# A change to a kernel

A Trainium2 kernel in raw Bass. Each change is traced through the code before it is run; then its result is given, and at the end why.

## The inputs

From the reference program:

~~~python
kernel_name = 'mk_prb_d2_jaxref_r8_466ff4'
~~~

The reference program's inputs, by name, type and shape:

~~~text
L0_attn_u: float32 [2, 1024, 256]
L0_attn_W_in: float32 [256, 1288]
L0_attn_conv_w: float32 [768, 4]
L0_attn_conv_b: float32 [768]
L0_attn_dt_bias: float32 [8]
L0_attn_A_log: float32 [8]
L0_attn_D_param: float32 [8]
L0_attn_norm_w: float32 [512]
L0_attn_W_out: float32 [512, 256]
L0_ffn_w_gate_up: float32 [2048, 256]
L0_ffn_w_proj: float32 [256, 1024]
L1_attn_W_qkv: float32 [768, 256]
L1_attn_b_qkv: float32 [768]
L1_attn_W_out: float32 [256, 256]
L1_attn_b_out: float32 [256]
L1_ffn_weight: float32 [256, 256]
L1_ffn_bias: float32 [256]
L1_ffn_ln_gamma: float32 [256]
L1_ffn_ln_beta: float32 [256]
~~~

## The kernel

This version passes the check below. Parts that the changes do not touch are left out, as marked.

~~~python
from contextlib import ExitStack
import concourse.bass as bass
from concourse import mybir
F32 = mybir.dt.float32
BF16 = mybir.dt.bfloat16
F16 = mybir.dt.float16
ALU = mybir.AluOpType
ACT = mybir.ActivationFunctionType
AX = mybir.AxisListType
P = 128
B, L, D = 2, 1024, 256
KD = D // P
SPAN = 512
SPANS = L // SPAN
TT = SPAN // P
NT = L // P
DI, DS, NH, HD, TAPS = 512, 128, 8, 64, 4
CONV = DI + 2 * DS
NXC, NZ = CONV // P, DI // P
FH = 1024
NJ = FH // P
GROUP = 64
AH, AD = 16, 16
HG = 4
GROUPS = AH // HG
VW = 32
BLOCKS = [(0, 0), (0, 1), (1, 0), (1, 1), (0, 2), (2, 0)]
KROWS = len(BLOCKS) * AD
MROWS = 3
NEG = -1.0e30
TILES = [
# ... lines 32 to 41 left out
NTILE = len(TILES)
PSET = [0, 1, 3, 2, 0, 1, 2, 0, 1]
UNITS2 = NTILE * HG
UNITS1 = NT * HG
AHEAD = 4
TURN_MAX = 31
STACKS = 3
def build(nc, u, W_in, conv_w, conv_b, dt_bias, A_log, D_param, norm_w, W_out0, w_gate_up, w_proj,
          W_qkv, b_qk, b_v, W_out1, b_out1, w_ffn, b_ffn, gamma, beta, out):
    with ExitStack() as ctx:
        def sb(name, shape, dt=F32):
            return ctx.enter_context(nc.sbuf_tensor(name, shape, dt))
        all_sems = []
        def sem(name):
            s = ctx.enter_context(nc.semaphore(name))
            all_sems.append(s)
            return s
# ... lines 59 to 62 left out
        wqkvT = sb("wqkvT", [P, KD, 3 * D])
        wo1T = sb("wo1T", [P, KD, D])
# ... lines 65 to 68 left out
        mask1 = sb("mask1", [P, L], BF16)
# ... lines 70 to 74 left out
        cb = sb("cb", [P, NXC])
        nw = sb("nw", [P, NZ])
        dpar = sb("dpar", [P, NZ])
        dtb = sb("dtb", [NH, 1])
        nega = sb("nega", [NH, 1])
        bqk = sb("bqk", [P, 4])
        bv = sb("bv", [P, D])
        bo = sb("bo", [P, D])
        gam = sb("gam", [P, KD])
        bet = sb("bet", [P, KD])
        x = sb("x", [P, NT, D])
        xn = sb("xn", [P, TT, D])
        xnT = sb("xnT", [P, KD, SPAN])
        xhi = sb("xhi", [P, KD, SPAN], F16)
        xlo = sb("xlo", [P, KD, SPAN], F16)
        arena_a = sb("arena_a", [P, 2 * NXC * (SPAN + 3) + NXC * SPAN])
        arena_b = sb("arena_b", [P, 8192])
        arena_c = sb("arena_c", [P, 4096])
        arena_d = sb("arena_d", [P, 4096])
        xs_mem = sb("xs_mem", [P, NXC * SPAN])
        zs_mem = sb("zs_mem", [P, NZ * SPAN])
# ... lines 96 to 102 left out
        yf = arena_b[:, 6144:8192].rearrange("p (i t) -> p i t", i=NZ)
        stacks = arena_b[:, :].bitcast(BF16)
        stacks3 = arena_d[:, :].bitcast(BF16)
        six = [stacks[:, 4096 * k:4096 * (k + 1)] for k in range(4)] + [stacks3[:, 0:4096], stacks3[:, 4096:8192]]
        qst = [six[2 * k].rearrange("p (h t) -> p h t", h=HG) for k in range(STACKS)]
        kst = [six[2 * k + 1].rearrange("p (h t) -> p h t", h=HG) for k in range(STACKS)]
        hparts = arena_c[:, :].bitcast(F16)
        hhi = hparts[:, 0:NJ * SPAN].rearrange("p (j t) -> p j t", j=NJ)
        hlo = hparts[:, NJ * SPAN:].rearrange("p (j t) -> p j t", j=NJ)
        vext = arena_c[:, :].rearrange("p (t h c) -> p t h c", t=NT, h=AH)
        xs = xs_mem[:, :].rearrange("p (i t) -> p i t", i=NXC)
        xg16 = xs_mem[:, 0:2048].bitcast(F16)
        xghi = xg16[:, 0:KD * L].rearrange("p (k t) -> p k t", k=KD)
# ... lines 116 to 124 left out
        xdt, xw, sdec = arena_d[:, 256:768], arena_d[:, 768:1280], arena_d[:, 1280:1792]
        state = arena_d[:, 1792:2816].rearrange("p (m e) -> p m e", m=2)
        yv = arena_d[:, 2816:3328].rearrange("p (i t) -> p i t", i=NZ)
        ysq = arena_d[:, 3328:3840].rearrange("p (i t) -> p i t", i=NZ)
        ysq2 = arena_d[:, 3840:4096].rearrange("p (i t) -> p i t", i=2)
        yacc = sb("yacc", [P, SPAN])
        junk = xn[:, :, :].rearrange("p t d -> p (t d)").bitcast(BF16).rearrange("p (a k) -> p a k", a=2)
        osb = hacc
        mx = sb("mx", [P, GROUPS, UNITS1])
        nm = sb("nm", [UNITS1, MROWS, P], BF16)
        nmr = sb("nmr", [UNITS1, 2, P])
        recd = sb("recd", [P, 16])
        dtv = arena_c[0:NH, 0:6 * SPAN].rearrange("h (a t) -> h a t", a=6)
# ... lines 138 to 145 left out
        mm = ctx.enter_context(nc.psum_tensor("mm", [P, 4, 512], F32))
        bank_t = ctx.enter_context(nc.psum_tensor("bank_t", [P, 512], F32))
        bank_g = ctx.enter_context(nc.psum_tensor("bank_g", [P, 512], F32))
        bank_y = ctx.enter_context(nc.psum_tensor("bank_y", [P, 512], F32))
        bank_s = ctx.enter_context(nc.psum_tensor("bank_s", [P, 512], F32))
        acum_d = nc.dram_tensor("acum_d", [NH, L], F32).ap()
        qk_d = nc.dram_tensor("qk_d", [3, 2 * D, L], BF16).ap()
# ... lines 153 to 160 left out
def setup_weights(nc, outer, m):
    g = type("Mem", (), m)
    with ExitStack() as ctx:
        def sem(name):
            return ctx.enter_context(nc.semaphore(name))
# ... lines 166 to 179 left out
        gscale = gs[:, 96:112].bitcast(BF16)
        fsum, fhalf, fneg = gs[:, 112:113], gs[:, 113:114], gs[:, 114:115]
        ones = g.ysq[:, 0, :]
        ld_gu, ld_small, ld_l1 = [sem(f"ld_gu{i}") for i in range(3)], sem("ld_small"), sem("ld_l1")
        cast_done, v, made, turned, copied, aexp_ready = (
            sem("cast_done"), sem("v"), sem("made"), sem("turned"), sem("copied"), sem("aexp_ready"))
        cleared = sem("cleared")
        with nc.Block() as block:
            @block.sync
            def _(sp):
                gu = g.w_gate_up.rearrange("(t p) d -> p t d", p=P)
                for half in range(2):
                    sp.dma_start(stage_gu[:, 8 * half:8 * half + 8, :], gu[:, 8 * half:8 * half + 8, :]).then_inc(ld_gu[half], 16)
                sp.dma_start(stage_p, g.w_proj.rearrange("(r p) h -> p r h", p=P)).then_inc(ld_gu[2], 16)
                sp.dma_start(st_f, g.w_ffn.rearrange("(k p) o -> p k o", p=P)).then_inc(ld_l1, 16)
                sp.dma_start(g.win[:, :, :], g.W_in.rearrange("(k p) n -> p k n", p=P)).then_inc(ld_small, 16)
                for dst, src in (
                    (g.wo0[:, :, :], g.W_out0.rearrange("(i p) n -> p i n", p=P)),
                    (g.wqkvT[:, :, :], g.W_qkv.rearrange("(k p) n -> p k n", p=P)),
                    (g.wo1T[:, :, :], g.W_out1.rearrange("(k p) n -> p k n", p=P)),
                    (g.cw[:, :, :].rearrange("p i w -> p (i w)"), g.conv_w),
                    (g.cb[:, :], g.conv_b),
                    (g.nw[:, :], g.norm_w),
                    (g.dpar[:, :], g.D_param),
                    (g.dtb[:, :], g.dt_bias),
                    (alog, g.A_log),
                    (g.bqk[:, :], g.b_qk),
                    (g.gam[:, :], g.gamma),
                    (g.bet[:, :], g.beta),
                    (g.bv[:, :], g.b_v.partition_broadcast(P)),
                    (g.bo[:, :], g.b_out1.partition_broadcast(P)),
                    (bf2, g.b_ffn.partition_broadcast(P)),
                ):
                    sp.dma_start(dst, src).then_inc(ld_small, 16)
            NSMALL = 16 * 16
            @block.gpsimd
            def _(pool):
                pool.memset(g.identf[:, :], 0.0).then_inc(cleared, 1)
                pool.memset(g.identb[:, :], 0.0).then_inc(cleared, 1)
                pool.memset(g.upper[:, :], 1.0).then_inc(cleared, 1)
                pool.memset(g.mask1[:, :], 0.0).then_inc(cleared, 1)
                pool.memset(g.restart[:, :], 1.0).then_inc(cleared, 1)
                pool.memset(g.mask2[:, :], 0.0).then_inc(cleared, 1)
                pool.memset(g.ones1[:, :], 1.0).then_inc(cleared, 1)
                pool.memset(g.mhalf[:, :], -0.5).then_inc(cleared, 1)
                pool.memset(ones, 1.0).then_inc(cleared, 1)
                pool.wait_ge(cleared, 9)
                for t in (g.identf, g.identb):
                    pool.affine_select(out=t[:, :], in_=t[:, :], compare_op=ALU.not_equal, fill=1.0, base=0,
                                       pattern=[[-1, P]], channel_multiplier=1).then_inc(made, 1)
                pool.affine_select(out=g.upper[:, :], in_=g.upper[:, :], compare_op=ALU.is_ge, fill=0.0, base=0,
                                   pattern=[[1, P]], channel_multiplier=-1).then_inc(made, 1)
                pool.affine_select(out=g.mask1[:, L - P:L], in_=g.mask1[:, L - P:L], compare_op=ALU.is_ge, fill=NEG,
                                   base=0, pattern=[[-1, P]], channel_multiplier=1).then_inc(made, 1)
                pool.affine_select(out=g.mask2[:, :], in_=g.mask2[:, :], compare_op=ALU.is_ge, fill=NEG, base=0,
                                   pattern=[[1, P]], channel_multiplier=-1).then_inc(made, 1)
                pool.memset(g.restart[:, :].rearrange("h (c t) -> h c t", t=P)[:, :, 0:1], 0.0).then_inc(made, 1)
            @block.scalar
            def _(act):
                for piece in range(3):
                    act.wait_ge(ld_gu[piece], 16)
                    if piece:
                        act.wait_ge(v, 11 * piece)
                    nc.scalar.copy(wb, stage[:, 2048 * piece:2048 * (piece + 1)].rearrange(
                        "p (g e) -> p g e", e=GROUP)).then_inc(cast_done, 1)
                act.wait_ge(ld_small, NSMALL)
                nc.scalar.activation(aexp, alog, ACT.Exp).then_inc(aexp_ready, 1)
            @block.vector
            def _(dve):
                for piece in range(3):
                    n = 11 * piece
                    dve.wait_ge(cast_done, piece + 1)
                    nc.vector.tensor_reduce(gsum, wb, AX.X, ALU.add, apply_absolute_value=True).then_inc(v, 1)
                    dve.wait_ge(v, n + 1)
                    nc.vector.tensor_scalar(gscale, gsum, 1.0 / GROUP, 1e-8, ALU.mult, ALU.max).then_inc(v, 1)
                    dve.wait_ge(v, n + 2)
                    nc.vector.tensor_scalar(th, gscale, 257.0 / 512.0, None, ALU.mult).then_inc(v, 1)
                    nc.vector.tensor_scalar(nth, gscale, -257.0 / 512.0, None, ALU.mult).then_inc(v, 1)
                    dve.wait_ge(v, n + 4)
                    wide = [P, 32, GROUP]
                    nc.vector.tensor_tensor(gt, wb, th.unsqueeze(2).broadcast_to(wide), ALU.is_gt).then_inc(v, 1)
                    nc.vector.tensor_tensor(lt, wb, nth.unsqueeze(2).broadcast_to(wide), ALU.is_lt).then_inc(v, 1)
                    dve.wait_ge(v, n + 6)
                    nc.vector.tensor_tensor(gt, gt, lt, ALU.subtract).then_inc(v, 1)
                    dve.wait_ge(v, n + 7)
                    nc.vector.tensor_tensor(lt, gt, gscale.unsqueeze(2).broadcast_to(wide), ALU.mult).then_inc(v, 1)
                    dve.wait_ge(v, n + 8)
                    nc.vector.tensor_tensor(gt, lt, wb, ALU.subtract).then_inc(v, 1)
                    dve.wait_ge(v, n + 9)
                    qv = quant[:, 2048 * piece:2048 * (piece + 1)].rearrange("p (g e) -> p g e", e=GROUP)
                    nc.vector.tensor_tensor(qv, wb, gt, ALU.add).then_inc(v, 1)
                    dve.wait_ge(v, n + 10)
                    nc.vector.tensor_copy(g.recd[:, 0:1], gsum[:, 0:1]).then_inc(v, 1)
                    dve.wait_ge(v, n + 11)
                dve.wait_ge(ld_l1, 16)
                nc.vector.tensor_reduce(fsum, st_f, AX.XY, ALU.add, apply_absolute_value=True).then_inc(v, 1)
                dve.wait_ge(turned, 1)
                nc.vector.tensor_scalar(fhalf, g.bank_s[:, 0:1], 0.5 / (D * D), 0.5e-5, ALU.mult, ALU.add).then_inc(v, 1)
                nc.vector.tensor_scalar(fneg, g.bank_s[:, 0:1], -0.5 / (D * D), -0.5e-5, ALU.mult, ALU.add).then_inc(v, 1)
                dve.wait_ge(v, 36)
                nc.vector.tensor_scalar(fgt, st_f, fhalf, None, ALU.is_gt).then_inc(v, 1)
                nc.vector.tensor_scalar(flt, st_f, fneg, None, ALU.is_lt).then_inc(v, 1)
                dve.wait_ge(v, 38)
                nc.vector.tensor_tensor(g.wfT[:, :, :], fgt, flt, ALU.subtract).then_inc(v, 1)
                dve.wait_ge(ld_small, NSMALL)
                for i in range(NZ):
                    nc.vector.tensor_scalar(g.wo0[:, i, :], g.wo0[:, i, :], g.nw[:, i:i + 1], None, ALU.mult).then_inc(v, 1)
                nc.vector.tensor_tensor(g.bo[:, :], g.bo[:, :], bf2, ALU.add).then_inc(v, 1)
                dve.wait_ge(aexp_ready, 1)
                nc.vector.tensor_scalar(g.nega[:, :], aexp, -1.0, None, ALU.mult).then_inc(v, 1)
                def bf(k):
                    return g.mm[:, k, :].bitcast(BF16)
                for t in range(4):
                    dve.wait_ge(turned, 2 + t)
                    src = bf(t).rearrange("p (t k h) -> p k t h", t=4, k=KD)
                    for k in range(KD):
                        nc.vector.tensor_copy(g.wguT[:, k, 512 * t:512 * (t + 1)].rearrange("p (t h) -> p t h", h=P),
                                              src[:, k, :, :]).then_inc(copied, 1)
                for r in range(2):
                    dve.wait_ge(turned, 6 + r)
                    nc.vector.tensor_copy(g.wpT[:, :, P * r:P * (r + 1)],
                                          bf(r).rearrange("p (j d) -> p j d", d=P)).then_inc(copied, 1)
            @block.tensor
            def _(pe):
                pe.wait_ge(cleared, 9)
                pe.wait_ge(v, 34)
                nc.tensor.matmul(g.bank_s[:, 0:1], ones, fsum, start=True, stop=True).then_inc(turned, 1)
                pe.wait_ge(made, 6)
                pe.wait_ge(v, 39)
                qgu = quant[:, 0:4096].rearrange("p (t k d) -> p t k d", t=16, k=KD)
                for t in range(4):
                    for tt in range(4):
                        for k in range(KD):
                            at = (tt * KD + k) * P
                            last = nc.tensor.transpose(g.mm[:, t, :].bitcast(BF16)[:, at:at + P],
                                                       qgu[:, 4 * t + tt, k, :], g.identb[:, :])
                    last.then_inc(turned, 1)
                qp = quant[:, 4096:6144].rearrange("p (r j h) -> p r j h", r=2, j=NJ)
                for r in range(2):
                    pe.wait_ge(copied, 2 * (r + 1))
                    for j in range(NJ):
                        last = nc.tensor.transpose(g.mm[:, r, :].bitcast(BF16)[:, j * P:(j + 1) * P],
                                                   qp[:, r, j, :], g.identb[:, :])
                    last.then_inc(turned, 1)
def one_sequence(nc, m):
    g = type("Mem", (), m)
    sem, b = g.sem, g.b
# ... lines 327 to 329 left out
    mm_full = sem("mm_full")
    act_read, dve_read = sem("act_read"), sem("dve_read")
    xnT_ready, xlo_ready = sem("xnT_ready"), sem("xlo_ready")
# ... lines 333 to 345 left out
    hsq_ready, hacc_ready = sem("hsq_ready"), sem("hacc_ready")
    ysq_ready, ysq2_ready, yacc_ready = sem("ysq_ready"), sem("ysq2_ready"), sem("yacc_ready")
    ss_full, ss_var, ss_rstd = sem("ss_full"), sem("ss_var"), sem("ss_rstd")
    x_attn, x_biased = sem("x_attn"), sem("x_biased")
    q32_ready, q1_ready, qr_ready, q2_ready, q3_ready, qk_stored = (
        sem("q32_ready"), sem("q1_ready"), sem("qr_ready"), sem("q2_ready"), sem("q3_ready"), [sem("qk_stored0"), sem("qk_stored1")])
    v_const = sem("v_const")
    xgf_ready, xghi_ready, xglo_ready = sem("xgf_ready"), sem("xghi_ready"), sem("xglo_ready")
    stack_ones = sem("stack_ones")
    stack_loaded = [sem(f"stack_loaded{k}") for k in range(STACKS)]
    m_loaded = [sem(f"m_loaded{k}") for k in range(STACKS)]
    p1_full, p1_max = sem("p1_full"), sem("p1_max")
    st_full, exp_done, pv_done = sem("st_full"), sem("exp_done"), sem("pv_done")
# ... lines 359 to 363 left out
    fin_full, fin_ready = sem("fin_full"), sem("fin_ready")
    ring = []
    for span in range(SPANS):
        ring += ["act"] * (KD + 1 + NXC + NZ) + ["act", "dve"] * NJ + ["dve"] * TT
    R0 = len(ring) // SPANS
    for span in range(SPANS):
        ring += ["act"] * KD + ["act"] * 4 + ["dve"] * TT
    R1 = KD + 4 + TT
    def reads(n, who):
        return ring[:n + 1].count(who)
    def ring_free(pe, n):
        if n >= 4:
            pe.wait_ge(act_read if ring[n - 4] == "act" else dve_read, reads(n - 4, ring[n - 4]))
    def h_made(hn):
        span, j = divmod(hn, NJ)
        return reads(span * R0 + KD + 1 + NXC + NZ + 2 * j + 1, "dve")
    LAYER0_DONE = reads(SPANS * R0 - 1, "dve")
    RING_DONE = reads(len(ring) - 1, "dve")
    turns = []
    for step in range(GROUPS + 1):
# ... lines 384 to 390 left out
    def pv_before(gr, T):
        def used(group, tile):
            return NTILE * group + (NTILE if tile == 2 else tile + 1)
        same = [t for t in range(T) if PSET[t] == PSET[T]]
        if same:
            return used(gr, same[-1])
        same = [t for t in range(NTILE) if PSET[t] == PSET[T]]
        return used(gr - 1, same[-1]) if gr else 0
    def max_units(step, n):
        if step >= GROUPS:
            return range(0)
        if step == 0:
            return range(UNITS1) if n == 0 else range(0)
        return range(AHEAD) if n == 0 else range(n + AHEAD - 1, min(n + AHEAD, UNITS1))
    xin = g.u[b].rearrange("(t p) d -> p t d", p=P)
    xout = g.out[b].rearrange("(t p) d -> p t d", p=P)
    bank_t, bank_g, bank_y, bank_s, mm = g.bank_t, g.bank_g, g.bank_y, g.bank_s, g.mm
    LN1 = NT
    with nc.Block() as block:
        @block.sync
        def _(sp):
            for half in range(SPANS):
                sp.dma_start(g.x[:, TT * half:TT * (half + 1), :], xin[:, TT * half:TT * (half + 1), :]).then_inc(x_loaded[half], 16)
            for s in range(SPANS):
                sp.wait_ge(acum_ready, s + 1)
                sp.dma_start(g.acum_d[:, SPAN * s:SPAN * (s + 1)], g.dtv[:, 5, :]).then_inc(acum_stored, 16)
                sp.wait_ge(acum_stored, 16 * (s + 1))
                for cc in range(TT):
                    c = TT * s + cc
                    if c >= 2:
                        sp.wait_ge(edec_ready, c - 1)
                        sp.wait_ge(wend_diff, c - 1)
                    sp.dma_start(g.bca[c % 2], g.acum_d[:, P * c:P * (c + 1)].partition_broadcast(P)).then_inc(
                        bca_loaded[c % 2], 16)
            for s in range(SPANS):
                for f in range(4):
                    n = 4 * s + f
                    rows, cols = slice(P * f, P * (f + 1)), slice(SPAN * s, SPAN * (s + 1))
                    for part, ready in enumerate((q1_ready, q2_ready, q3_ready)):
                        sp.wait_ge(ready, n + 1)
                        sp.dma_start(g.qk_d[part, rows, cols], qkp(g, n % 2, part)).then_inc(qk_stored[n % 2], 16)
            for k in range(2):
                sp.wait_ge(qk_stored[k], 16 * 3 * 2 * SPANS)
            def load_stacks(gr):
                k = gr % STACKS
                if gr == 0:
                    sp.wait_ge(dve_read, LAYER0_DONE)
                if gr >= STACKS:
                    sp.wait_ge(st_full, UNITS2 * (gr - STACKS + 1))
                for r, (pq, pk) in enumerate(BLOCKS):
                    rows = slice(AD * r, AD * (r + 1))
                    for dst, part, base in ((g.qst[k], pq, 0), (g.kst[k], pk, D)):
                        f0 = base + AD * HG * gr
                        sp.dma_start(dst[rows, :, :], g.qk_d[part, f0:f0 + AD * HG, :].rearrange(
                            "(h d) t -> d h t", d=AD)).then_inc(stack_loaded[k], 16)
            def store_max(gr):
                sp.wait_ge(m_split, 4 * (gr + 1))
                for r in range(MROWS):
                    dst = g.qst[gr % STACKS][KROWS + r:KROWS + r + 1, :, :].rearrange("o h (i q) -> o (h i) q", q=P)
                    sp.dma_start(dst, g.nm[:, r, :]).then_inc(m_loaded[gr % STACKS], 16)
            for gr in range(STACKS):
                load_stacks(gr)
            for gr in range(GROUPS):
                store_max(gr)
                if 1 <= gr and gr + STACKS - 1 < GROUPS:
                    load_stacks(gr + STACKS - 1)
            for t in range(NT):
                sp.wait_ge(fin_ready, t + 1)
                sp.dma_start(xout[:, t, :], g.x[:, t, :]).then_inc(x_out, 16)
            sp.wait_ge(x_out, 16 * NT)
# ... lines 461 to 463 left out
            def inverse_root(n, cols, src, dst, wait, done):
                pool.wait_ge(wait, n)
                nc.gpsimd.tensor_tensor(dst[:, cols], src[:, cols], g.mhalf[:, cols], ALU.pow).then_inc(done, 1)
# ... lines 467 to 514 left out
        def _(act):
            def ring_wait(n):
                act.wait_ge(mm_full, n + 1)
# ... lines 518 to 533 left out
            for s in range(SPANS):
# ... lines 535 to 553 left out
                for i in range(NXC):
                    ring_wait(n)
                    if s:
                        act.wait_ge(xs_ready, NXC * s)
                    nc.scalar.copy(g.raw[s % 2][:, i, 3:3 + SPAN], mm[:, n % 4, :]).then_inc(conv_first, 1)
                    nc.scalar.activation(g.cv[:, i, :], mm[:, n % 4, :], ACT.Identity, bias=g.cb[:, i:i + 1],
                                         scale=g.cw[:, i, 3:4]).then_inc(act_read, 1)
# ... lines 561 to 574 left out
                for cc in range(TT):
                    for j in (2 * cc, 2 * cc + 1):
                        hn = NJ * s + j
                        ring_wait(n)
                        if hn >= 2:
                            act.wait_ge(dve_read, h_made(hn - 2))
                        nc.scalar.activation(g.hsil[:, hn % 2, :], mm[:, n % 4, :], ACT.Silu).then_inc(act_read, 1)
                        n += 2
                        act.wait_ge(dve_read, h_made(hn))
                        if s and j == 0:
                            act.wait_ge(mm_full, s * R0)
                        nc.scalar.copy(g.hhi[:, j, :], g.h32[:, hn % 3, :]).then_inc(hhi_ready, 1)
                    if cc + 1 < TT:
                        decays(TT * s + cc + 1)
            for s in range(SPANS):
                n = SPANS * R0 + s * R1
                for k in range(KD):
                    ring_wait(n)
                    if s:
                        act.wait_ge(mm_full, SPANS * R0 + s * R1)
                    if s == 0 and k == 0:
                        act.wait_ge(y_full, NT)
                        act.wait_ge(cdec_ready, NT - 1)
                    nc.scalar.copy(g.xnT[:, k, :], mm[:, n % 4, :]).then_inc(xnT_ready, 1)
                    if s:
                        act.wait_ge(xglo_ready, KD * s)
                    nc.scalar.activation(g.xgf[:, k, :], mm[:, n % 4, :], ACT.Identity, bias=g.bet[:, k:k + 1],
                                         scale=g.gam[:, k:k + 1]).then_inc(act_read, 1)
                    n += 1
                    act.wait_ge(act_read, reads(n - 1, "act"))
                    nc.scalar.copy(g.xghi[:, k, SPAN * s:SPAN * (s + 1)], g.xgf[:, k, :]).then_inc(xghi_ready, 1)
                for f in range(4):
                    qn = 4 * s + f
# ... lines 608 to 614 left out
                    act.wait_ge(act_read, reads(n - 1, "act"))
                    nc.scalar.copy(qkp(g, qn % 2, 0), g.hsil[:, qn % 2, :]).then_inc(q1_ready, 1)
                    act.wait_ge(qr_ready, qn + 1)
                    nc.scalar.copy(qkp(g, qn % 2, 1), g.hsq[:, qn % 2, :]).then_inc(q2_ready, 1)
            def take_o(k):
                act.wait_ge(pv_done, NTILE * (k // 2) + (3, NTILE)[k % 2])
                if k:
                    act.wait_ge(bt_full, turns.index(("o", k - 1)) + 1)
                nc.scalar.copy(g.osb[:, :], bank_s[:, :]).then_inc(osb_ready, 1)
            for gr in range(GROUPS):
                for n in range(UNITS2):
                    T, h = divmod(n, HG)
                    unit = UNITS2 * gr + n
                    if gr and n == 2:
                        take_o(2 * gr - 1)
                    if n == 18:
                        take_o(2 * gr)
                    act.wait_ge(st_full, unit + 1)
                    if h == 0 and (before := pv_before(gr, T)):
                        act.wait_ge(pv_done, before)
# ... lines 635 to 644 left out
        def _(dve):
            def layer_norm(span_no, s):
# ... lines 647 to 654 left out
                cols = slice(TT * s, TT * (s + 1))
                nc.vector.tensor_scalar(g.veps[:, cols], g.mv[:, cols, 1], 1e-5, None, ALU.add).then_inc(ln_var, 1)
                dve.wait_ge(ln_rstd, span_no + 1)
                for i in range(TT):
                    t = TT * s + i
                    nc.vector.tensor_scalar(g.xn[:, i, :], g.x[:, t, :], g.mv[:, t, 0:1], g.rstd[:, t:t + 1],
                                            ALU.subtract, ALU.mult).then_inc(xn_ready, 1)
            wide_h = [P, NH, HD]
            for s in range(SPANS):
# ... lines 664 to 709 left out
                def end_decay(c):
                    dve.wait_ge(bca_loaded[c % 2], 16 * (c // 2 + 1))
                    if c:
                        dve.wait_ge(wend_exp, c)
                    nc.vector.tensor_tensor(g.wend[:, 0, :], g.bca[c % 2][:, :, P - 1], g.dtok[:, c % TT, 0:NH],
                                            ALU.subtract).then_inc(wend_diff, 1)
# ... lines 716 to 727 left out
                for cc in range(TT):
# ... lines 729 to 769 left out
                    for i in range(NZ):
                        nc.vector.scalar_tensor_tensor(
                            out=g.yv[:, i, :], in0=g.xs[:, i, P * cc:P * (cc + 1)], scalar=g.dpar[:, i:i + 1],
                            in1=bank_y[:, P * i:P * (i + 1)], op0=ALU.mult, op1=ALU.add).then_inc(yv_ready, 1)
                    dve.wait_ge(yv_ready, NZ * (c + 1))
                    if s and cc == 0:
                        dve.wait_ge(mm_full, s * R0)
                    nc.vector.tensor_tensor(g.yf[:, :, P * cc:P * (cc + 1)], g.yv[:, :, :],
                                            g.zs[:, :, P * cc:P * (cc + 1)], ALU.mult).then_inc(yf_ready, 1)
                dve.wait_ge(ss_full, s + 1)
                nc.vector.tensor_scalar(g.vss[:, 0:TT], bank_g[:, 0:TT], 1.0 / DI, 1e-5, ALU.mult, ALU.add).then_inc(ss_var, 1)
                nc.vector.tensor_scalar(g.vss[:, TT:2 * TT], bank_g[:, TT:2 * TT], 1.0 / FH, 1.1920929e-07, ALU.mult, ALU.add).then_inc(ss_var, 1)
                dve.wait_ge(ss_rstd, s + 1)
                for i in range(TT):
                    t, n = TT * s + i, (s + 1) * R0 - TT + i
                    dve.wait_ge(mm_full, n + 1)
                    nc.vector.scalar_tensor_tensor(out=g.x[:, t, :], in0=mm[:, n % 4, 0:D], scalar=g.rss[:, i:i + 1],
                                                   in1=g.x[:, t, :], op0=ALU.mult, op1=ALU.add).then_inc(x_attn, 1)
                    dve.wait_ge(x_attn, t + 1)
                    nc.vector.scalar_tensor_tensor(out=g.x[:, t, :], in0=mm[:, n % 4, D:2 * D], scalar=g.rss[:, TT + i:TT + i + 1],
                                                   in1=g.x[:, t, :], op0=ALU.mult, op1=ALU.add).then_inc(dve_read, 1)
            for s in range(SPANS):
                n = SPANS * R0 + s * R1
                dve.wait_ge(dve_read, LAYER0_DONE)
                if s:
                    dve.wait_ge(mm_full, n)
                layer_norm(SPANS + s, s)
                dve.wait_ge(xn_ready, TT * (SPANS + s + 1))
                xt = g.x[:, TT * s:TT * (s + 1), :]
                nc.vector.tensor_tensor(xt, xt, g.bo[:, :].unsqueeze(1).broadcast_to([P, TT, D]), ALU.add).then_inc(x_biased, 1)
                for k in range(KD):
                    dve.wait_ge(xghi_ready, KD * s + k + 1)
# ... lines 802 to 807 left out
                        dve.wait_ge(q3_ready, qn - 1)
                    nc.vector.tensor_tensor(g.hsq[:, qn % 2, :], g.hsil[:, qn % 2, :], qkp(g, qn % 2, 0), ALU.subtract).then_inc(qr_ready, 1)
                    dve.wait_ge(q2_ready, qn + 1)
                    if qn >= 2:
                        dve.wait_ge(qk_stored[qn % 2], 16 * 3 * (qn // 2))
                    nc.vector.tensor_tensor(qkp(g, qn % 2, 2), g.hsq[:, qn % 2, :], qkp(g, qn % 2, 1), ALU.subtract).then_inc(q3_ready, 1)
                dve.wait_ge(v_const, 1)
                for i in range(TT):
                    rn = n + KD + 4 + i
                    dve.wait_ge(mm_full, rn + 1)
                    nc.vector.tensor_tensor(g.vext[:, TT * s + i, :, 0:AD],
                                            mm[:, rn % 4, 0:D].rearrange("p (h d) -> p h d", d=AD),
                                            g.bv[:, :].rearrange("p (h d) -> p h d", d=AD), ALU.add).then_inc(dve_read, 1)
            def maximum(gr, v):
                h, i = divmod(v, NT)
                V, n = UNITS1 * gr + v, P * (i + 1)
                scores = mm[:, 2 * (V % 2):2 * (V % 2) + 2, :].rearrange("p a k -> p (a k)")[:, 0:n]
                dve.wait_ge(p1_full, V + 1)
                nc.vector.tensor_tensor_reduce(g.junk[:, V % 2, 0:n], scores, g.mask1[:, L - n:L], 1.0, NEG,
                                               ALU.add, ALU.max, g.mx[:, gr, v:v + 1]).then_inc(p1_max, 1)
            def split_max(gr):
                use = turns.index(("m", gr))
                dve.wait_ge(bt_full, use + 1)
                nc.vector.tensor_scalar(g.nmr[:, 0, :], bank_t[0:UNITS1, 0:P], -1.0, None, ALU.mult).then_inc(bt_read, 1)
                dve.wait_ge(bt_read, use + 1)
                if gr:
                    dve.wait_ge(m_loaded[(gr - 1) % STACKS], 16 * MROWS * ((gr - 1) // STACKS + 1))
                nc.vector.tensor_copy(g.nm[:, 0, :], g.nmr[:, 0, :]).then_inc(m_split, 1)
                dve.wait_ge(m_split, 4 * gr + 1)
                nc.vector.tensor_tensor(g.nmr[:, 1, :], g.nmr[:, 0, :], g.nm[:, 0, :], ALU.subtract).then_inc(m_split, 1)
                dve.wait_ge(m_split, 4 * gr + 2)
                nc.vector.tensor_copy(g.nm[:, 1, :], g.nmr[:, 1, :]).then_inc(m_split, 1)
                dve.wait_ge(m_split, 4 * gr + 3)
                nc.vector.tensor_tensor(g.nm[:, 2, :], g.nmr[:, 1, :], g.nm[:, 1, :], ALU.subtract).then_inc(m_split, 1)
            def normalise(k):
# ... lines 843 to 846 left out
                if k:
                    dve.wait_ge(bt_read, use)
                nc.vector.reciprocal(g.recd[:, :].rearrange("p (i h) -> p i h", h=HG), t4[:, :, :, AD]).then_inc(recd_ready, 1)
                dve.wait_ge(recd_ready, k + 1)
                dst = g.on[:, TT * c:TT * (c + 1), AD * HG * gr:AD * HG * (gr + 1)].rearrange("p i (h d) -> p i h d", d=AD)
# ... lines 852 to 873 left out
        def _(pe):
            def turn(out, src):
                rows = src.shape[0]
                return nc.tensor.transpose(out, src, g.identf[0:rows, 0:rows])
# ... lines 878 to 885 left out
            for s in range(SPANS):
# ... lines 887 to 890 left out
                def project(c0, cols):
                    ring_free(pe, n)
                    for k in range(KD):
                        last = nc.tensor.matmul(mm[0:cols, n % 4, :], g.win[:, k, c0:c0 + cols], g.xnT[:, k, :],
                                                start=(k == 0), stop=(k == KD - 1))
                    last.then_inc(mm_full, 1)
# ... lines 897 to 966 left out
                for i in range(TT):
# ... lines 968 to 973 left out
                    for i2 in range(NZ):
                        last = nc.tensor.matmul(mm[:, n % 4, 0:D], g.yf[:, i2, cols], g.wo0[:, i2, :],
                                                start=(i2 == 0), stop=(i2 == NZ - 1))
                    last.then_inc(mm_full, 1)
                    n += 1
            for s in range(SPANS):
                n = SPANS * R0 + s * R1
                turn_xn(n, TT * (SPANS + s))
                n += KD
                pe.wait_ge(xnT_ready, KD * (SPANS + s + 1))
                for f in range(4):
                    ring_free(pe, n)
                    for k in range(KD):
                        last = nc.tensor.matmul(mm[:, n % 4, :], g.wqkvT[:, k, P * f:P * (f + 1)], g.xnT[:, k, :],
                                                start=(k == 0), stop=(k == KD - 1))
                    last.then_inc(mm_full, 1)
                    n += 1
                for i in range(TT):
                    ring_free(pe, n)
                    for k in range(KD):
                        last = nc.tensor.matmul(mm[:, n % 4, 0:D], g.xnT[:, k, P * i:P * (i + 1)],
                                                g.wqkvT[:, k, 2 * D:3 * D], start=(k == 0), stop=(k == KD - 1))
                    last.then_inc(mm_full, 1)
                    n += 1
            def scores_for_max(gr, v):
                h, i = divmod(v, NT)
                V, k = UNITS1 * gr + v, gr % STACKS
                if v == 0:
                    pe.wait_ge(stack_loaded[k], 16 * 2 * len(BLOCKS) * (gr // STACKS + 1))
                    pe.wait_ge(dve_read, RING_DONE)
                if V >= 2:
                    pe.wait_ge(p1_max, V - 1)
                for a in range(0, P * (i + 1), 512):
                    nk = min(512, P * (i + 1) - a)
                    last = nc.tensor.matmul(mm[:, 2 * (V % 2) + a // 512, 0:nk], g.qst[k][0:KROWS, h, P * i:P * (i + 1)],
                                            g.kst[k][0:KROWS, h, a:a + nk], start=True, stop=True)
                last.then_inc(p1_full, 1)
            def bank_t_free(what):
                use = turns.index(what)
                if use:
                    pe.wait_ge(bt_read, use)
            def turn_max(gr):
                bank_t_free(("m", gr))
                pe.wait_ge(p1_max, UNITS1 * (gr + 1))
                nc.tensor.transpose(bank_t[0:UNITS1, 0:P], g.mx[:, gr, :], g.identf[:, :]).then_inc(bt_full, 1)
            def turn_output(k):
                bank_t_free(("o", k))
                pe.wait_ge(osb_ready, k + 1)
                for i in range(TT):
                    last = turn(bank_t[:, P * i:P * (i + 1)], g.osb[:, P * i:P * (i + 1)])
                last.then_inc(bt_full, 1)
            def scores_less_max(gr, n):
                T, h = divmod(n, HG)
                unit, k = UNITS2 * gr + n, gr % STACKS
                if n == 0:
                    pe.wait_ge(m_loaded[k], 16 * MROWS * (gr // STACKS + 1))
                    pe.wait_ge(stack_ones, STACKS)
                if unit >= 2:
                    pe.wait_ge(exp_done, unit - 1)
                bank = (bank_g, bank_y)[unit % 2]
                for col, kt, q0, nq in TILES[T]:
                    diagonal = q0 == P * kt
                    last = nc.tensor.matmul(bank[:, col:col + nq], g.kst[k][0:KROWS + MROWS, h, P * kt:P * (kt + 1)],
                                            g.qst[k][0:KROWS + MROWS, h, q0:q0 + nq], start=True, stop=not diagonal)
                    if diagonal:
                        last = nc.tensor.matmul(bank[:, col:col + P], g.identb[:, :], g.mask2[:, :], start=False, stop=True)
                last.then_inc(st_full, 1)
            def values(gr, T):
# ... lines 1042 to 1044 left out
                if T == 0 and gr == 0:
                    pe.wait_ge(v_const, 2)
                parts = [(T, r) for r in TILES[T]]
                if T == 2:
# ... lines 1049 to 1058 left out
            for step in range(GROUPS + 1):
                gr = step - 1
                for n in range(UNITS2):
                    for v in max_units(step, n):
                        scores_for_max(step, v)
                    if gr < 0:
                        if n == TURN_MAX:
                            turn_max(step)
                        continue
                    scores_less_max(gr, n)
                    if step >= 2 and n == 3:
                        turn_output(2 * (step - 2) + 1)
                    if n % HG == HG - 1 and n >= HG:
# ... lines 1072 to 1079 left out
            for t in range(NT):
                cols = slice(P * t, P * (t + 1))
                pe.wait_ge(bt_read, len(turns) if t >= TT else len(turns) - 1)
                pe.wait_ge(exp_done, UNITS2 * GROUPS)
                if t >= 2:
# ... lines 1085 to 1091 left out
                if t == 0:
                    pe.wait_ge(p1_max, UNITS1 * GROUPS)
                    pe.wait_ge(xglo_ready, KD * SPANS)
                for k in range(KD):
# ... lines 1096 to 1099 left out
                                                stop=(k == KD - 1 and part is g.xglo))
                last.then_inc(fin_full, 1)
def qkp(g, slot, part):
    v = g.h32[:, :, :].rearrange("p a t -> p (a t)").bitcast(BF16)
    at = (3 * slot + part) * SPAN
    return v[:, at:at + SPAN]
def onT(g, slot):
    return g.hsil[:, slot, 0:KD * P].rearrange("p (k q) -> p k q", k=KD)
def kernel(L0_attn_u, L0_attn_W_in, L0_attn_conv_w, L0_attn_conv_b, L0_attn_dt_bias, L0_attn_A_log,
           L0_attn_D_param, L0_attn_norm_w, L0_attn_W_out, L0_ffn_w_gate_up, L0_ffn_w_proj, L1_attn_W_qkv,
           L1_attn_b_qkv, L1_attn_W_out, L1_attn_b_out, L1_ffn_weight, L1_ffn_bias, L1_ffn_ln_gamma,
           L1_ffn_ln_beta):
    import numpy as _np
    import concourse.bacc as _bacc
    from concourse import mybir as _mybir
    from concourse.bass_utils import run_bass_kernel_spmd as _run
    def by_partition(v):
        return _np.asarray(v).reshape(-1, P).T
    laid = {
        "u": L0_attn_u,
        "W_in": L0_attn_W_in,
        "conv_w": _np.asarray(L0_attn_conv_w).reshape(NXC, P, TAPS).transpose(1, 0, 2).reshape(P, NXC * TAPS),
        "conv_b": by_partition(L0_attn_conv_b),
        "dt_bias": _np.asarray(L0_attn_dt_bias).reshape(NH, 1),
        "A_log": _np.asarray(L0_attn_A_log).reshape(NH, 1),
        "D_param": by_partition(_np.repeat(_np.asarray(L0_attn_D_param), HD)),
        "norm_w": by_partition(L0_attn_norm_w),
        "W_out0": L0_attn_W_out,
        "w_gate_up": L0_ffn_w_gate_up,
        "w_proj": L0_ffn_w_proj,
        "W_qkv": _np.asarray(L1_attn_W_qkv).T,
        "b_qk": by_partition(L1_attn_b_qkv[:2 * D]),
        "b_v": L1_attn_b_qkv[2 * D:],
        "W_out1": _np.asarray(L1_attn_W_out).T,
        "b_out1": L1_attn_b_out,
        "w_ffn": _np.asarray(L1_ffn_weight).T,
        "b_ffn": L1_ffn_bias,
        "gamma": by_partition(L1_ffn_ln_gamma),
        "beta": by_partition(L1_ffn_ln_beta),
    }
    nc = _bacc.Bacc("TRN2", target_bir_lowering=False, num_devices=1)
    arrays, args = {}, {}
    for name, a in laid.items():
        a = _np.ascontiguousarray(a)
        arrays[f"in_{name}"] = a
        args[name] = nc.dram_tensor(f"in_{name}", a.shape, _mybir.dt.from_np(a.dtype), kind="ExternalInput").ap()
    out = nc.dram_tensor("out_x", (B, L, D), F32, kind="ExternalOutput").ap()
    build(nc, out=out, **args)
    r = _run(nc, [arrays], core_ids=[0])
    return r.results[0]["out_x"]
~~~

## The check

Each version is built for the chip and then run in the instruction-level simulator with its race detector on. The run must end, and the outputs must be finite and agree with the reference within bounds. A version can fail by a data race, a semaphore race, a deadlock, NaN or inf, wrong values, a read of memory that it has not written, or a refusal by the build. The simulator fills memory that was never written with NaN and refuses most reads of bytes that still belong to an earlier tile.

## Change 1, to the kernel above

~~~diff
--- before.py
+++ after.py
@@ -46,6 +46,7 @@
 AHEAD = 4
 TURN_MAX = 31
 STACKS = 3
+MAX_ORDER = [7, 0, 6, 1, 5, 2, 4, 3]
 def build(nc, u, W_in, conv_w, conv_b, dt_bias, A_log, D_param, norm_w, W_out0, w_gate_up, w_proj,
           W_qkv, b_qk, b_v, W_out1, b_out1, w_ffn, b_ffn, gamma, beta, out):
     with ExitStack() as ctx:
@@ -78,15 +79,14 @@
         dtb = sb("dtb", [NH, 1])
         nega = sb("nega", [NH, 1])
         bqk = sb("bqk", [P, 4])
-        bv = sb("bv", [P, D])
+        bv = sb("bv", [P, KD])
         bo = sb("bo", [P, D])
         gam = sb("gam", [P, KD])
         bet = sb("bet", [P, KD])
         x = sb("x", [P, NT, D])
         xn = sb("xn", [P, TT, D])
         xnT = sb("xnT", [P, KD, SPAN])
-        xhi = sb("xhi", [P, KD, SPAN], F16)
-        xlo = sb("xlo", [P, KD, SPAN], F16)
+        xparts = sb("xparts", [P, 2 * KD * SPAN], F16)
         arena_a = sb("arena_a", [P, 2 * NXC * (SPAN + 3) + NXC * SPAN])
         arena_b = sb("arena_b", [P, 8192])
         arena_c = sb("arena_c", [P, 4096])
@@ -106,6 +106,8 @@
         six = [stacks[:, 4096 * k:4096 * (k + 1)] for k in range(4)] + [stacks3[:, 0:4096], stacks3[:, 4096:8192]]
         qst = [six[2 * k].rearrange("p (h t) -> p h t", h=HG) for k in range(STACKS)]
         kst = [six[2 * k + 1].rearrange("p (h t) -> p h t", h=HG) for k in range(STACKS)]
+        xhi = xparts[:, 0:KD * SPAN].rearrange("p (k t) -> p k t", k=KD)
+        xlo = xparts[:, KD * SPAN:].rearrange("p (k t) -> p k t", k=KD)
         hparts = arena_c[:, :].bitcast(F16)
         hhi = hparts[:, 0:NJ * SPAN].rearrange("p (j t) -> p j t", j=NJ)
         hlo = hparts[:, NJ * SPAN:].rearrange("p (j t) -> p j t", j=NJ)
@@ -128,7 +130,7 @@
         ysq = arena_d[:, 3328:3840].rearrange("p (i t) -> p i t", i=NZ)
         ysq2 = arena_d[:, 3840:4096].rearrange("p (i t) -> p i t", i=2)
         yacc = sb("yacc", [P, SPAN])
-        junk = xn[:, :, :].rearrange("p t d -> p (t d)").bitcast(BF16).rearrange("p (a k) -> p a k", a=2)
+        junk = xn[:, :, :].rearrange("p t d -> p (t d)").bitcast(BF16)
         osb = hacc
         mx = sb("mx", [P, GROUPS, UNITS1])
         nm = sb("nm", [UNITS1, MROWS, P], BF16)
@@ -183,7 +185,7 @@
         ld_gu, ld_small, ld_l1 = [sem(f"ld_gu{i}") for i in range(3)], sem("ld_small"), sem("ld_l1")
         cast_done, v, made, turned, copied, aexp_ready = (
             sem("cast_done"), sem("v"), sem("made"), sem("turned"), sem("copied"), sem("aexp_ready"))
-        cleared = sem("cleared")
+        cleared, bv_wide, bv_turned = sem("cleared"), sem("bv_wide"), sem("bv_turned")
         with nc.Block() as block:
             @block.sync
             def _(sp):
@@ -206,7 +208,7 @@
                     (g.bqk[:, :], g.b_qk),
                     (g.gam[:, :], g.gamma),
                     (g.bet[:, :], g.beta),
-                    (g.bv[:, :], g.b_v.partition_broadcast(P)),
+                    (g.bv[:, :], g.b_v),
                     (g.bo[:, :], g.b_out1.partition_broadcast(P)),
                     (bf2, g.b_ffn.partition_broadcast(P)),
                 ):
@@ -285,6 +287,11 @@
                 for i in range(NZ):
                     nc.vector.tensor_scalar(g.wo0[:, i, :], g.wo0[:, i, :], g.nw[:, i:i + 1], None, ALU.mult).then_inc(v, 1)
                 nc.vector.tensor_tensor(g.bo[:, :], g.bo[:, :], bf2, ALU.add).then_inc(v, 1)
+                for k in range(KD):
+                    nc.vector.tensor_scalar(g.ysq[:, 1 + k, :], ones, g.bv[:, k:k + 1], None, ALU.mult).then_inc(bv_wide, 1)
+                dve.wait_ge(v, 44)
+                dve.wait_ge(bv_turned, 1)
+                nc.vector.tensor_tensor(g.bo[:, :], g.bo[:, :], g.bank_g[:, 0:D], ALU.add).then_inc(v, 1)
                 dve.wait_ge(aexp_ready, 1)
                 nc.vector.tensor_scalar(g.nega[:, :], aexp, -1.0, None, ALU.mult).then_inc(v, 1)
                 def bf(k):
@@ -306,6 +313,11 @@
                 nc.tensor.matmul(g.bank_s[:, 0:1], ones, fsum, start=True, stop=True).then_inc(turned, 1)
                 pe.wait_ge(made, 6)
                 pe.wait_ge(v, 39)
+                pe.wait_ge(bv_wide, KD)
+                for k in range(KD):
+                    last = nc.tensor.matmul(g.bank_g[:, 0:D], g.ysq[:, 1 + k, :], g.wo1T[:, k, :],
+                                            start=(k == 0), stop=(k == KD - 1))
+                last.then_inc(bv_turned, 1)
                 qgu = quant[:, 0:4096].rearrange("p (t k d) -> p t k d", t=16, k=KD)
                 for t in range(4):
                     for tt in range(4):
@@ -349,7 +361,7 @@
     x_attn, x_biased = sem("x_attn"), sem("x_biased")
     q32_ready, q1_ready, qr_ready, q2_ready, q3_ready, qk_stored = (
         sem("q32_ready"), sem("q1_ready"), sem("qr_ready"), sem("q2_ready"), sem("q3_ready"), [sem("qk_stored0"), sem("qk_stored1")])
-    v_const = sem("v_const")
+    v_const, v_full, v_read = sem("v_const"), sem("v_full"), sem("v_read")
     xgf_ready, xghi_ready, xglo_ready = sem("xgf_ready"), sem("xghi_ready"), sem("xglo_ready")
     stack_ones = sem("stack_ones")
     stack_loaded = [sem(f"stack_loaded{k}") for k in range(STACKS)]
@@ -367,8 +379,8 @@
         ring += ["act"] * (KD + 1 + NXC + NZ) + ["act", "dve"] * NJ + ["dve"] * TT
     R0 = len(ring) // SPANS
     for span in range(SPANS):
-        ring += ["act"] * KD + ["act"] * 4 + ["dve"] * TT
-    R1 = KD + 4 + TT
+        ring += ["act"] * KD + ["act"] * 4
+    R1 = KD + 4
     def reads(n, who):
         return ring[:n + 1].count(who)
     def ring_free(pe, n):
@@ -396,11 +408,12 @@
             return used(gr, same[-1])
         same = [t for t in range(NTILE) if PSET[t] == PSET[T]]
         return used(gr - 1, same[-1]) if gr else 0
+    def row_of(v):
+        h, o = divmod(v, NT)
+        return h, MAX_ORDER[o], (0 if o % 2 == 0 else 2 + o // 2 % 2)
     def max_units(step, n):
         if step >= GROUPS:
             return range(0)
-        if step == 0:
-            return range(UNITS1) if n == 0 else range(0)
         return range(AHEAD) if n == 0 else range(n + AHEAD - 1, min(n + AHEAD, UNITS1))
     xin = g.u[b].rearrange("(t p) d -> p t d", p=P)
     xout = g.out[b].rearrange("(t p) d -> p t d", p=P)
@@ -595,7 +608,7 @@
                     if s == 0 and k == 0:
                         act.wait_ge(y_full, NT)
                         act.wait_ge(cdec_ready, NT - 1)
-                    nc.scalar.copy(g.xnT[:, k, :], mm[:, n % 4, :]).then_inc(xnT_ready, 1)
+                    nc.scalar.copy(xn_of(g, s)[:, k, :], mm[:, n % 4, :]).then_inc(xnT_ready, 1)
                     if s:
                         act.wait_ge(xglo_ready, KD * s)
                     nc.scalar.activation(g.xgf[:, k, :], mm[:, n % 4, :], ACT.Identity, bias=g.bet[:, k:k + 1],
@@ -621,6 +634,11 @@
                 if k:
                     act.wait_ge(bt_full, turns.index(("o", k - 1)) + 1)
                 nc.scalar.copy(g.osb[:, :], bank_s[:, :]).then_inc(osb_ready, 1)
+            for t in range(NT):
+                act.wait_ge(v_const, 1)
+                act.wait_ge(v_full, t + 1)
+                nc.scalar.copy(g.vext[:, t, :, 0:AD], (bank_g, bank_y)[t % 2][:, 0:D].rearrange(
+                    "p (h d) -> p h d", d=AD)).then_inc(v_read, 1)
             for gr in range(GROUPS):
                 for n in range(UNITS2):
                     T, h = divmod(n, HG)
@@ -811,20 +829,13 @@
                     if qn >= 2:
                         dve.wait_ge(qk_stored[qn % 2], 16 * 3 * (qn // 2))
                     nc.vector.tensor_tensor(qkp(g, qn % 2, 2), g.hsq[:, qn % 2, :], qkp(g, qn % 2, 1), ALU.subtract).then_inc(q3_ready, 1)
-                dve.wait_ge(v_const, 1)
-                for i in range(TT):
-                    rn = n + KD + 4 + i
-                    dve.wait_ge(mm_full, rn + 1)
-                    nc.vector.tensor_tensor(g.vext[:, TT * s + i, :, 0:AD],
-                                            mm[:, rn % 4, 0:D].rearrange("p (h d) -> p h d", d=AD),
-                                            g.bv[:, :].rearrange("p (h d) -> p h d", d=AD), ALU.add).then_inc(dve_read, 1)
             def maximum(gr, v):
-                h, i = divmod(v, NT)
+                h, i, at = row_of(v)
                 V, n = UNITS1 * gr + v, P * (i + 1)
-                scores = mm[:, 2 * (V % 2):2 * (V % 2) + 2, :].rearrange("p a k -> p (a k)")[:, 0:n]
+                scores = mm[:, :, :].rearrange("p a k -> p (a k)")[:, 512 * at:512 * at + n]
                 dve.wait_ge(p1_full, V + 1)
-                nc.vector.tensor_tensor_reduce(g.junk[:, V % 2, 0:n], scores, g.mask1[:, L - n:L], 1.0, NEG,
-                                               ALU.add, ALU.max, g.mx[:, gr, v:v + 1]).then_inc(p1_max, 1)
+                nc.vector.tensor_tensor_reduce(g.junk[:, 512 * at:512 * at + n], scores, g.mask1[:, L - n:L], 1.0, NEG,
+                                               ALU.add, ALU.max, g.mx[:, gr, NT * h + i:NT * h + i + 1]).then_inc(p1_max, 1)
             def split_max(gr):
                 use = turns.index(("m", gr))
                 dve.wait_ge(bt_full, use + 1)
@@ -984,28 +995,30 @@
                 for f in range(4):
                     ring_free(pe, n)
                     for k in range(KD):
-                        last = nc.tensor.matmul(mm[:, n % 4, :], g.wqkvT[:, k, P * f:P * (f + 1)], g.xnT[:, k, :],
+                        last = nc.tensor.matmul(mm[:, n % 4, :], g.wqkvT[:, k, P * f:P * (f + 1)], xn_of(g, s)[:, k, :],
                                                 start=(k == 0), stop=(k == KD - 1))
                     last.then_inc(mm_full, 1)
                     n += 1
-                for i in range(TT):
-                    ring_free(pe, n)
-                    for k in range(KD):
-                        last = nc.tensor.matmul(mm[:, n % 4, 0:D], g.xnT[:, k, P * i:P * (i + 1)],
-                                                g.wqkvT[:, k, 2 * D:3 * D], start=(k == 0), stop=(k == KD - 1))
-                    last.then_inc(mm_full, 1)
-                    n += 1
+            def value_tile(t):
+                if t >= 2:
+                    pe.wait_ge(v_read, t - 1)
+                for k in range(KD):
+                    last = nc.tensor.matmul((bank_g, bank_y)[t % 2][:, 0:D],
+                                            xn_of(g, t // TT)[:, k, P * (t % TT):P * (t % TT + 1)],
+                                            g.wqkvT[:, k, 2 * D:3 * D], start=(k == 0), stop=(k == KD - 1))
+                last.then_inc(v_full, 1)
             def scores_for_max(gr, v):
-                h, i = divmod(v, NT)
+                h, i, at = row_of(v)
                 V, k = UNITS1 * gr + v, gr % STACKS
                 if v == 0:
                     pe.wait_ge(stack_loaded[k], 16 * 2 * len(BLOCKS) * (gr // STACKS + 1))
                     pe.wait_ge(dve_read, RING_DONE)
-                if V >= 2:
-                    pe.wait_ge(p1_max, V - 1)
+                ago = 2 if v % 2 == 0 else 4
+                if V >= ago:
+                    pe.wait_ge(p1_max, V - ago + 1)
                 for a in range(0, P * (i + 1), 512):
                     nk = min(512, P * (i + 1) - a)
-                    last = nc.tensor.matmul(mm[:, 2 * (V % 2) + a // 512, 0:nk], g.qst[k][0:KROWS, h, P * i:P * (i + 1)],
+                    last = nc.tensor.matmul(mm[:, at + a // 512, 0:nk], g.qst[k][0:KROWS, h, P * i:P * (i + 1)],
                                             g.kst[k][0:KROWS, h, a:a + nk], start=True, stop=True)
                 last.then_inc(p1_full, 1)
             def bank_t_free(what):
@@ -1025,6 +1038,8 @@
             def scores_less_max(gr, n):
                 T, h = divmod(n, HG)
                 unit, k = UNITS2 * gr + n, gr % STACKS
+                if unit == 0:
+                    pe.wait_ge(v_read, NT)
                 if n == 0:
                     pe.wait_ge(m_loaded[k], 16 * MROWS * (gr // STACKS + 1))
                     pe.wait_ge(stack_ones, STACKS)
@@ -1062,6 +1077,10 @@
                     for v in max_units(step, n):
                         scores_for_max(step, v)
                     if gr < 0:
+                        if n == 0:
+                            continue
+                        if n % 4 == 0 and n <= 4 * NT:
+                            value_tile(n // 4 - 1)
                         if n == TURN_MAX:
                             turn_max(step)
                         continue
@@ -1103,6 +1122,8 @@
     v = g.h32[:, :, :].rearrange("p a t -> p (a t)").bitcast(BF16)
     at = (3 * slot + part) * SPAN
     return v[:, at:at + SPAN]
+def xn_of(g, s):
+    return g.xnT if s == 0 else g.xparts[:, :].bitcast(F32).rearrange("p (k t) -> p k t", k=KD)
 def onT(g, slot):
     return g.hsil[:, slot, 0:KD * P].rearrange("p (k q) -> p k q", k=KD)
 def kernel(L0_attn_u, L0_attn_W_in, L0_attn_conv_w, L0_attn_conv_b, L0_attn_dt_bias, L0_attn_A_log,
@@ -1129,7 +1150,7 @@
         "w_proj": L0_ffn_w_proj,
         "W_qkv": _np.asarray(L1_attn_W_qkv).T,
         "b_qk": by_partition(L1_attn_b_qkv[:2 * D]),
-        "b_v": L1_attn_b_qkv[2 * D:],
+        "b_v": by_partition(L1_attn_b_qkv[2 * D:]),
         "W_out1": _np.asarray(L1_attn_W_out).T,
         "b_out1": L1_attn_b_out,
         "w_ffn": _np.asarray(L1_ffn_weight).T,
~~~

### Trace

1. The diff, in order.
 - `MAX_ORDER` is new.
 - `bv` shrinks to [P, KD], and its load is no longer broadcast.
 - `xhi`/`xlo` become halves of `xparts`. `junk` becomes flat.
 - Setup gains `bv_wide` and `bv_turned`, two `tensor_scalar` writes to `ysq[:, 1..2]`, two matmuls into `bank_g`, and an add into `bo`.
 - `v_full` and `v_read` are new. The ring loses TT "dve" entries per layer-1 span, so R1 = 6.
 - `row_of` is new, and `max_units` loses its step-0 case.
 - ACT writes span 1 of the normalised input to `xn_of(g, 1)` and copies V into `vext`. The DVE V block goes.
 - `maximum` and `scores_for_max` take bank `at`. `value_tile` uses `bank_g`/`bank_y`. `scores_less_max` gains a wait.
 - The step-0 PE loop is spread out, and `b_v` is laid by partition.

2. Is the folded bias the right number? `by_partition` gives bv[p,k] = b_v[128k+p]. `ysq[:, 1+k, :]` holds that value in all 128 columns. The matmul contracts over p with `wo1T[:, k, :]`, whose row p is row 128k+p of W_out1 transposed. So every row of `bank_g` gets W_out1·b_v. Attention weights sum to one after the division by column `AD`, so adding this to `bo` equals adding b_v to V.

3. Setup counts. `v` is 33 after three pieces, 34 after `fsum`, 36, 38, 39 after `wfT`, 43 after four `wo0` scalings and 44 after `bo`. `dve.wait_ge(v, 44)` therefore covers the first `bo` write before the second add reads it. The later increments, 45 and 46, feed no printed wait. NSMALL still matches 16 loads.

4. Does DVE read `ones` ordered after the Pool memset? DVE has no `cleared` wait of its own. It passed `dve.wait_ge(turned, 1)`, and that matmul followed `pe.wait_ge(cleared, 9)`, so the chain holds. `wo1T` reaches PE through DVE's full `ld_small` wait and then `pe.wait_ge(bv_wide, KD)`. DVE increments `bv_wide` twice before it waits on `bv_turned`, and PE needs only v 39, made 6 and bv_wide 2, so no cycle arises. The add has one PSUM input, which the Trainium skill allows for the Vector engine.

5. Do `ysq[:, 1]` and `[:, 2]` (arena_d 3456 to 3712) overlap setup staging? The staging layout is among the left-out lines of setup_weights, so it stays open. The neighbouring `ones` sits at 3328 in the same view.

6. `xparts`: 2·2·512 F16 is 4096 bytes, or 1024 F32 = KD·SPAN, so the view fits. The first ACT write at s = 1 comes after `ring_wait(n)` and `act.wait_ge(mm_full, SPANS * R0 + s * R1)`, so every layer-0 matmul that read `xhi`/`xlo` has finished. PE reads it after `xnT_ready` reaches KD·(SPANS+2). `xnT` is now written once in layer 1 and keeps span 0 for `value_tile`.

7. Ring. Layer 1 has 2 + 4 act entries per span. PE, ACT and DVE all start from `SPANS * R0 + s * R1`. For s = 1 the first index minus 4 is f = 0 of span 0, an act entry, which suits `ring_free`. DVE's `mm_full >= n` at s = 1 covers the span-0 transposes of `xn`.

8. `RING_DONE` counts "dve" reads, and the ring now ends in act entries, so RING_DONE = LAYER0_DONE. Can V = 0 overwrite mm banks that ACT still reads for the last q/k projections? `scores_for_max` also waits on `stack_loaded`. Those DMAs follow both `qk_stored` waits, which need `q1_ready` for all eight n. Each q1 copy follows `act.wait_ge(act_read, reads(n - 1, "act"))`, a completion wait on the mm read. The last act reads are therefore ordered before the first score, by this longer chain.

9. Banks for the maxima.
 - Even o gives i = 7, 6, 5, 4: 1024 to 640 columns, banks 0 and 1.
 - Odd o gives i = 0, 1, 2, 3: up to 512 columns, banks 2, 3, 2, 3.
 - V = 2 waits p1_max ≥ 1, V = 4 waits 3, V = 5 waits 2 (unit 1, bank 2). V = 9 waits 6 (unit 5, bank 2).
 - Group starts keep this, because UNITS1 = 32 is a multiple of 8.

 `junk` spans 0–1023, 1024–1535 and 1536–2047 fit in 2048 bf16, and each reuse follows the same wait pair. `mx` gets column NT·h+i, the order that `store_max` expects.

10. Step 0: v = 0..3 at n = 0, then v = n+3 up to 31 at n = 28. `turn_max` at 31 needs 32 maxima, all issued by then. `value_tile` runs at n = 4, 8, ..., 32, which is t = 0..7. The DVE loop calling `maximum` is left out. The printed `max_units` gives the same ascending v, so its sequence of maxima is unaltered if it uses that function.

11. V tiles. `value_tile(t)` waits v_read ≥ t−1, so tile t−2 of the same bank has been copied. The first writes to `bank_g`/`bank_y` follow `dve_read` LAYER0_DONE and the q/k chain, hence the printed layer-0 reads too. ACT waits v_const and v_full t+1; PE needs nothing else from ACT in step 0, so they progress together. Unit 0 waits `v_read` 8 before overwriting `bank_g`, and PV comes later, so `vext` is complete before it is read. This replaces the ordering that the removed DVE `dve_read` increments gave.

12. ACT writes `vext`, which aliases `hhi`, behind `v_const` ≥ 1, the same guard that the removed DVE block had. Its Pool side is left out. ACT copying PSUM to SBUF with a strided output is legal. SBUF use falls by about 1 KiB.

13. Weighing. No printed line leads to a fault. The riskiest access is the first score write into mm with the weakened RING_DONE, closed by `stack_loaded` through `q1_ready`. What remains open is the unseen setup layout around `ysq` and the widening bitcast of `xparts`. The forecast is that it passes.

Verdict before the run: it passes the check (chance of passing: 82 in 100).

### Result

The version passed the check.

## Why change 1 passed

A near version failed with a data race:

~~~text
RaceCondition: Single-core race (core 0)
WRITE(xn) without proper synchronization with prior op WRITE(xn) which is DVE instruction #344, but this WRITE is only synchronized with DVE instructions through #343.
Prior Instruction I-2186 : DVE TENSOR_TENSOR_REDUCE_ADD_MAX wait:S[p1_full]>=2 out=[dt.bfloat16@xn_set+1024:[[2048, 128], [1, 128]], dt.float32@mx_set:[[128, 128], [1, 1]]] in=[dt.float32@mm_set+1024:[[2048, 128], [1, 128]], dt.bfloat16@mask1_set+896:[[1024, 128], [1, 128]], -1000000000000000000000000000000, 1] isa_opcode=174 verify=True op_name=TENSOR_TENSOR_REDUCE_ADD_MAX rd1_en=True subdim=0 shape=CustomDveShape.TTSS imm2=0.0 row=1 perf_max=0 stateful=False 
[cut]
~~~

From that version to this one:

~~~diff
--- before.py
+++ after.py
@@ -131,5 +131,5 @@
         ysq2 = arena_d[:, 3840:4096].rearrange("p (i t) -> p i t", i=2)
         yacc = sb("yacc", [P, SPAN])
-        junk = xn[:, :, :].rearrange("p t d -> p (t d)").bitcast(BF16).rearrange("p (a k) -> p a k", a=2)
+        junk = xn[:, :, :].rearrange("p t d -> p (t d)").bitcast(BF16)
         osb = hacc
         mx = sb("mx", [P, GROUPS, UNITS1])
@@ -835,5 +835,5 @@
                 scores = mm[:, :, :].rearrange("p a k -> p (a k)")[:, 512 * at:512 * at + n]
                 dve.wait_ge(p1_full, V + 1)
-                nc.vector.tensor_tensor_reduce(g.junk[:, V % 2, 0:n], scores, g.mask1[:, L - n:L], 1.0, NEG,
+                nc.vector.tensor_tensor_reduce(g.junk[:, 512 * at:512 * at + n], scores, g.mask1[:, L - n:L], 1.0, NEG,
                                                ALU.add, ALU.max, g.mx[:, gr, NT * h + i:NT * h + i + 1]).then_inc(p1_max, 1)
             def split_max(gr):
~~~

The easiest break was the scratch output of `maximum`. The change lets an odd unit run further ahead: `ago = 2 if v % 2 == 0 else 4`. Within group 0, the only printed wait tying one maximum to an earlier one is that PE wait, passed to DVE through `p1_full`. So a scratch region must not be reused sooner than the wait covers.

The near version kept `g.junk[:, V % 2, 0:n]`, reused every second unit. Its message names V = 1 as the prior write: `p1_full` >= 2, input `mm_set+1024` (bank 2), output `xn_set+1024`, 128 columns. The later write is likely V = 3, in the same half. V = 3 has no `p1_max` wait of its own. V = 2's wait of 1 covers only V = 0, which fits "only synchronized with DVE instructions through #343" against #344.

The passing line `g.junk[:, 512 * at:512 * at + n]` ties scratch to the score bank. Even units use columns 0 to 1023 and wait for V-2; odd units alternate between 1024 and 1536 and wait for V-4. V = 5, the next at 1024, waits for p1_max 2, so V = 1 is done. The rule is that two DVE writes to the same bytes need a covering wait or an explicit drain between them. The kernel before the change kept `V % 2` safely because every unit from V = 2 on waited for `p1_max` >= V - 1, so unit V - 2, the last user of the same half, was done.

On a chip. No chip run of this version is shown, and a pass in the simulator leaves that open.

The trace in hindsight. The forecast was right. Step 9 decided it: it ran the bank waits by hand and tied the three scratch spans to the same waits, which is what separates this version from the near one. 

Several closures rested on left-out lines: the setup staging near `ysq` (step 5), the readers of `xhi`/`xlo` (step 6), the DVE loop that calls `maximum` (step 10) and Pool's side of `v_const` (step 12). The pass settles these for the simulator only. Step 13 ranked the `RING_DONE` access as riskiest; the near run shows the scratch reuse was at least as exposed.

To carry over. When a change lengthens the distance at which a wait lets an engine run ahead, check every buffer that wait guarded, including a scratch output that nothing reads, against its own reuse distance.
